# A change to a kernel

A Trainium2 kernel in Tile for eight cores. Each change is traced through the code before it is run; then its result is given, and at the end why.

## The reference

~~~python
import numpy as np
import jax
import jax.numpy as jnp
def _softmax(x, axis=-1):
    return jax.nn.softmax(x, axis=axis)
def _gelu(x):
    return jax.nn.gelu(x, approximate=True)
def _silu(x):
    return jax.nn.silu(x)
def _sigmoid(x):
    return jax.nn.sigmoid(x)
def _layernorm(x, axis=-1, eps=1e-05):
    m = jnp.mean(x, axis=axis, keepdims=True)
    v = jnp.var(x, axis=axis, keepdims=True)
    return (x - m) / jnp.sqrt(v + eps)
def _scatter_add(tgt, idx, src, axis=0):
    return tgt.at[idx].add(src)
def _segment_sum(src, seg, n):
    return jax.ops.segment_sum(src, seg, n)
kernel_name = 'mk_seq_postln_d1_jaxref_r2_810fc7'
def setup_float32(seed: int=0):
    np.random.seed(seed)
    _w = jnp.asarray
    def _L0_attn_setup():
        import jax, jax.numpy as jnp
        import numpy as np
        NUM_HEADS = 16
        key = jax.random.key(0)
        kx, kq, kk, kv = jax.random.split(key, 4)
        N, S, D = (2, 2048, 512)
        scale = 1.0 / np.sqrt(D)
        x = jax.random.normal(kx, (N, S, D), dtype=jnp.float32)
        Wq = jax.random.normal(kq, (D, D), dtype=jnp.float32) * scale
        Wk = jax.random.normal(kk, (D, D), dtype=jnp.float32) * scale
        Wv = jax.random.normal(kv, (D, D), dtype=jnp.float32) * scale
        return {'x': x, 'Wq': Wq, 'Wk': Wk, 'Wv': Wv}
    _L0_attn_in = _L0_attn_setup()
    def _L0_ffn_setup():
        import jax, jax.numpy as jnp
        import numpy as np
        MAX_VAL = 100.0
        key = jax.random.key(0)
        k1, k2, k3 = jax.random.split(key, 3)
        B, S, D_IN, D_OUT = (4, 4096, 512, 512)
        x = jax.random.normal(k1, (B, S, D_IN), dtype=jnp.float32)
        weights = jax.random.normal(k2, (D_OUT, D_IN), dtype=jnp.float32)
        scale = jnp.ones((D_OUT,), dtype=jnp.float32)
        bias = jax.random.normal(k3, (D_OUT,), dtype=jnp.float32)
        return {'x': x, 'weights': weights, 'scale': scale, 'bias': bias}
    _L0_ffn_in = _L0_ffn_setup()
    _d = {'L0_attn_x': _L0_attn_in['x'], 'L0_attn_Wq': _L0_attn_in['Wq'], 'L0_attn_Wk': _L0_attn_in['Wk'], 'L0_attn_Wv': _L0_attn_in['Wv'], 'L0_ffn_weights': _L0_ffn_in['weights'], 'L0_ffn_scale': _L0_ffn_in['scale'], 'L0_ffn_bias': _L0_ffn_in['bias']}
    _x0 = _d['L0_attn_x']
    _d['L0_attn_x'] = jax.random.normal(jax.random.fold_in(jax.random.key(0), 1), (4, 2048, 512), dtype=_x0.dtype)
    del _x0
    return _d
def reference_float32(L0_attn_x, L0_attn_Wq, L0_attn_Wk, L0_attn_Wv, L0_ffn_weights, L0_ffn_scale, L0_ffn_bias):
    def _L0_attn_ref(x, Wq, Wk, Wv):
        import jax, jax.numpy as jnp
        import numpy as np
        NUM_HEADS = 16
        N, S, D = x.shape
        H = NUM_HEADS
        hd = D // H
        q = (x @ Wq.T).reshape(N, S, H, hd).transpose(0, 2, 1, 3)
        k = (x @ Wk.T).reshape(N, S, H, hd).transpose(0, 2, 1, 3)
        v = (x @ Wv.T).reshape(N, S, H, hd).transpose(0, 2, 1, 3)
        energy = jnp.einsum('nhqd,nhkd->nhqk', q, k)
        attn = jax.nn.softmax(energy / jnp.sqrt(jnp.float32(hd)), axis=3)
        out = jnp.einsum('nhql,nhld->nhqd', attn, v)
        return out.transpose(0, 2, 1, 3).reshape(N, S, D)
    def _L0_ffn_ref(x, weights, scale, bias):
        import jax, jax.numpy as jnp
        import numpy as np
        MAX_VAL = 100.0
        w = (weights >= 0.0).astype(x.dtype) * 2.0 - 1.0
        y = jnp.einsum('bsi,oi->bso', x, w)
        y = y * scale + bias
        y = jnp.clip(y, -MAX_VAL, MAX_VAL)
        return y
    x = L0_attn_x
    x = _layernorm(x + _L0_attn_ref(x, L0_attn_Wq, L0_attn_Wk, L0_attn_Wv), axis=-1)
    x = _layernorm(x + _L0_ffn_ref(x, L0_ffn_weights, L0_ffn_scale, L0_ffn_bias), axis=-1)
    return x
_drawn_inputs = setup_float32
def setup_float32(seed=0):
    import zlib
    import numpy as np
    out = dict(_drawn_inputs(seed))
    spreads = {'L0_ffn_scale': (1.0, 0.2)}
    factors = {}
    for name, (base, spread) in spreads.items():
        noise = np.random.default_rng([zlib.crc32(name.encode()), seed]).standard_normal(out[name].shape)
        drawn = base * np.exp(spread * noise) if base else spread * noise
        out[name] = jnp.asarray(drawn.astype(out[name].dtype))
    for name, factor in factors.items():
        out[name] = (out[name] * factor).astype(out[name].dtype)
    return out
def setup_inputs():
    return {k: jnp.asarray(v).astype(jnp.bfloat16) for k, v in setup_float32(0).items()}
def reference(**inputs):
    out = reference_float32(**{k: v.astype(jnp.float32) for k, v in inputs.items()})
    return jax.tree.map(lambda v: v.astype(jnp.bfloat16), out)
~~~

## The kernel

This version passes the check below. Parts that the changes do not touch are left out, as marked.

~~~python
# ... lines 1 to 9 stand in the diff
    nc = tc.nc
    bf = mybir.dt.bfloat16
    f32 = mybir.dt.float32
    ACT = mybir.ActivationFunctionType
    ALU = mybir.AluOpType
    ET = mybir.EngineType
    PSUM = bass.MemoryType.PSUM
    x = ins["L0_attn_x"]
    Wq, Wk, Wv = ins["L0_attn_Wq"], ins["L0_attn_Wk"], ins["L0_attn_Wv"]
    Wf, fs, fb = ins["L0_ffn_weights"], ins["L0_ffn_scale"], ins["L0_ffn_bias"]
    out = outs[0]
    out_rows = out[:, :, :].rearrange("n s d -> (n s) d").rearrange("(r t p) d -> t p r d", r=8, p=128)
    of = out[:, :, :].rearrange("n s d -> (n s) d")
    scale = 1.0 / (32.0 ** 0.5)
    xf = x[:, :, :].rearrange("n s d -> (n s) d")
    pid = nc.sync.partition_id()
    own = nc.sync.snap(pid * 1024)
    oth = nc.sync.snap((pid // 2) * 2048 + ((pid + 1) % 2) * 1024)
    import contextlib
    with contextlib.ExitStack() as es:
# ... lines 30 to 37 stand in the diff
        WfT = const.tile([128, 4, 512], bf, name="WfT")
        xTs = [const.tile([128, 8, 512], bf, name=f"xT{j}") for j in range(2)]
        xT = [xTs[j // 2][:, 4 * (j % 2):4 * (j % 2) + 4, :] for j in range(4)]
        KT = const.tile([128, 4, 2048], bf, name="KT")
        QT = const.tile([128, 4, 1024], bf, name="QT")
# ... lines 43 to 49 stand in the diff
        ident = const.tile([128, 128], bf, name="ident")
        sel = const.tile([128, 4], bf, name="sel")
        ones = const.tile([128, 32], bf, name="ones")
        rall = const.tile([128, 128], f32, name="rall")
        mhalf = const.tile([128, 4], f32, name="mhalf")
        epst = const.tile([128, 1], f32, name="epst")
        nc.scalar.preload_act_table_set("natural_log_exp_and_others")
        nc.sync.dma_start(out=w0[0], in_=Wk[0:128, :])
        nc.sync.dma_start(out=w0[1], in_=Wq[0:128, :])
        nc.sync.dma_start(out=xr[:, 0:4, :], in_=xf[bass.ds(own, 512), :].rearrange("(t p) d -> p t d", p=128))
        nc.sync.dma_start(out=w0[2], in_=Wv[0:128, :])
        def load_wT(dst, src, r0, r1):
            for c in range(4):
                nc.sync.dma_start_transpose(dst[:, c, r0:r1], src[r0:r1, c * 128:(c + 1) * 128])
        def load_xT(ck):
            base = own if ck < 2 else oth
            for c in range(4):
                nc.sync.dma_start_transpose(xT[ck][:, c, :],
                                            xf[bass.ds(base + (ck % 2) * 512, 512), c * 128:(c + 1) * 128])
# ... lines 69 to 75 left out
        nc.sync.dma_start(out=xr[:, 4:8, :], in_=xf[bass.ds(own + 512, 512), :].rearrange("(t p) d -> p t d", p=128))
        warm = const.tile([128, 256], bf, name="warm")
        nc.vector.memset(warm[:], 0.0)
        nc.gpsimd.memset(ident[:], 0.0)
        nc.gpsimd.affine_select(out=ident[:], in_=ident[:], compare_op=ALU.not_equal, fill=1.0,
# ... lines 81 to 84 left out
        nc.gpsimd.memset(sel[:], 0.0)
        nc.gpsimd.affine_select(out=sel[:], in_=sel[:], compare_op=ALU.not_equal, fill=1.0,
# ... lines 87 to 93 left out
        def later(fn):
            late.append(fn)
        def run_late():
            while late:
                late.pop(0)()
        late2 = []
        def later2(fn):
            late2.append(fn)
        def run_late2():
            run_late()
            while late2:
                late2.pop(0)()
        def misc(shape=(128, 512)):
            run_late()
            return psO.tile(list(shape), f32, name="misc", tag="misc")
        def proj_K(g, ck, ps=None):
            p = ps if ps is not None else misc()
            for c in range(4):
                nc.tensor.matmul(p[:, :], lhsT=WkT[:, c, g * 128:(g + 1) * 128], rhs=xT[ck][:, c, :],
                                 start=(c == 0), stop=(c == 3))
            later(lambda: nc.vector.tensor_copy(KT[:, g, ck * 512:(ck + 1) * 512], p[:, :]))
        def proj_Q(g, j, act=False, ps=None):
            p = ps if ps is not None else misc()
            for c in range(4):
                nc.tensor.matmul(p[:, :], lhsT=WqT[:, c, g * 128:(g + 1) * 128], rhs=xT[j][:, c, :],
                                 start=(c == 0), stop=(c == 3))
            if act:
                nc.scalar.copy(QT[:, g, j * 512:(j + 1) * 512], p[:, :])
            else:
                later(lambda: nc.vector.tensor_copy(QT[:, g, j * 512:(j + 1) * 512], p[:, :]))
        def proj_V(g, ck):
            p = misc((128, 4, 128))
            for i in range(4):
                for c in range(4):
                    nc.tensor.matmul(p[:, i, :], lhsT=xT[ck][:, c, i * 128:(i + 1) * 128],
                                     rhs=WvT[:, c, g * 128:(g + 1) * 128],
                                     start=(c == 0), stop=(c == 3), skip_group_check=True)
            later(lambda: nc.vector.tensor_copy(V[:, ck * 4:(ck + 1) * 4, g * 128:(g + 1) * 128], p[:]))
        def prep_ffn(c):
            t = work.tile([128, 512], bf, name="wsgn", tag="wsgn")
            nc.vector.tensor_scalar(t[:], WfT[:, c, :], scalar1=0.0, scalar2=2.0, op0=ALU.is_ge, op1=ALU.mult)
            nc.vector.scalar_tensor_tensor(WfT[:, c, :], t[:], -1.0, scb[:], op0=ALU.add, op1=ALU.mult)
        units = []
        ustart = []
        for bi, (g, q0, qn) in enumerate(BLOCKS):
            m = 512 // qn
            ustart.append(len(units))
            for kg in range(16 // m):
                for h in range(4):
                    units.append((bi, g, kg, h, q0, qn, m))
        ustart.append(len(units))
# ... lines 145 to 162 stand in the diff
                for u in range(s, e):
                    bi, g, kg, h, q0, qn, m = units[u]
                    if k >= m:
                        continue
                    kt = kg * m + k
                    nc.tensor.matmul(t[:, u - s, k * qn:(k + 1) * qn],
                                     lhsT=KT[32 * h:32 * h + 32, g, kt * 128:(kt + 1) * 128],
                                     rhs=QT[32 * h:32 * h + 32, g, q0:q0 + qn],
# ... lines 171 to 177 stand in the diff
                nc.scalar.activation(ring[:, a % RING:a % RING + (b - a), :], t[:, a - s:b - s, :], ACT.Exp, scale=scale)
                a = b
        def emit_PV(s, e):
# ... lines 181 to 188 stand in the diff
                    bi, g, kg, h, q0, qn, m = units[u]
                    if k >= m:
                        continue
                    kt = kg * m + k
                    pv = pvt[bi][0]
                    nc.tensor.matmul(pv[32 * h:32 * h + 32, 0:qn],
                                     lhsT=V[:, kt, g * 128 + h * 32:g * 128 + h * 32 + 32],
                                     rhs=ring[:, u % RING, k * qn:(k + 1) * qn],
                                     start=(kt == 0), stop=(kt == 15), skip_group_check=True)
        def emit_add(o):
            bi, g, kg, h, q0, qn, m = units[o * 8]
            r0 = (o * 8) % RING
            if o * 8 + 8 == n_units:
                return None
            pa = work.tile([128, 2048], bf, name="pa", tag="pa", bufs=2)
            if m == 1:
                nc.vector.tensor_tensor(pa[:].rearrange("p (a b) -> p a b", a=4), ring[:, r0:r0 + 4, :],
                                        ring[:, r0 + 4:r0 + 8, :], op=ALU.add)
            else:
                nc.vector.tensor_tensor(pa[:].rearrange("p (a b) -> p a b", a=8), ring[:, r0:r0 + 8, 0:256],
                                        ring[:, r0:r0 + 8, 256:512], op=ALU.add)
            return pa
        def emit_sum(o, pa):
            bi, g, kg, h, q0, qn, m = units[o * 8]
            sm = pvt[bi][1]
            n_o = (16 // m) * 4 // 8
            oo = o - ustart[bi] // 8
            if pa is None:
                todo = []
                for a in range(2):
                    for k in range(m):
                        todo.append([ring[:, (o * 8 + a * 4 + hh) % RING, k * qn:(k + 1) * qn] for hh in range(4)])
            elif m == 1:
                todo = [[pa[:, hh * 512:(hh + 1) * 512] for hh in range(4)]]
            else:
                parts = 256 // qn
                todo = []
                for a in range(2):
                    for k in range(parts):
                        todo.append([pa[:, (a * 4 + hh) * 256 + k * qn:(a * 4 + hh) * 256 + (k + 1) * qn] for hh in range(4)])
            for i, row in enumerate(todo):
                for hh in range(4):
                    nc.tensor.matmul(sm[32 * hh:32 * hh + 32, 0:qn], lhsT=ones[:], rhs=row[hh],
                                     start=(oo == 0 and i == 0), stop=(oo == n_o - 1 and i == len(todo) - 1),
                                     skip_group_check=True)
        def group_evac(bi, g, q0, qn, act=False):
            pv, sm = pvt.pop(bi)
            aT = work.tile([128, 512], bf, name="aT", tag="aT", bufs=2)
            sT = work.tile([128, 512], bf, name="sT", tag="sT", bufs=2)
            nc.vector.tensor_scalar(sT[:, 0:qn], sm[:, 0:qn], scalar1=1e38, scalar2=None, op0=ALU.min)
            if act:
                nc.scalar.copy(aT[:, 0:qn], pv[:, 0:qn])
# ... lines 241 to 267 stand in the diff
                                  in1=xr[:, t0:t0 + nt, g * 128:(g + 1) * 128], op=ALU.add)
            later(fin)
        def ln_stats(src, tag, act=False):
            nt = len(src)
            mv = work.tile([128, 4, 2], f32, name="mv" + tag, tag="mv" + tag)
            for t in range(nt):
                st = work.tile([128, 6], f32, name="st", tag="st")
                nc.vector.bn_stats(st[:], src[t])
                nc.vector.bn_aggr(mv[:, t, :], st[:])
            rs = work.tile([128, 4], f32, name="rs" + tag, tag="rs" + tag)
            if act:
                lv = work.tile([128, 4], f32, name="lv" + tag, tag="lv" + tag)
                nc.scalar.activation(lv[:, 0:nt], mv[:, 0:nt, 1], ACT.Ln, bias=epst[:, 0:1])
                nc.scalar.activation(rs[:, 0:nt], lv[:, 0:nt], ACT.Exp, scale=-0.5)
                return mv, rs
            nc.gpsimd.tensor_scalar(rs[:, 0:nt], mv[:, 0:nt, 1], scalar1=1e-5, scalar2=None, op0=ALU.add)
            nc.gpsimd.tensor_tensor(out=rs[:, 0:nt], in0=rs[:, 0:nt], in1=mhalf[:, 0:nt], op=ALU.pow)
# ... lines 285 to 288 left out
        evs = [xTs[0], xTs[1], Wqk] + [const.tile([128, 8, 514 if t == 4 else 512], bf, name=f"ev{t}") for t in range(5)]
        for e in evs[3:]:
            nc.gpsimd.memset(e[:], 0.0)
        evs = [evs[3], evs[4], evs[5], evs[6], evs[0], evs[1], evs[2], evs[7]]
# ... lines 293 to 299 left out
        def ln1_apply(t, eng):
            hb[t] = work.tile([128, 512], bf, name="hb", tag="hb", bufs=4)
            ln_apply(hb[t][:], xr[:, t, :], *l1.pop(t), 0, eng)
        def h_tr(t, alloc=misc, act=False):
            p = alloc((128, 4, 128))
            for c in range(4):
                nc.tensor.matmul(p[:, c, :], lhsT=hb[t][:, c * 128:(c + 1) * 128], rhs=ident[:], start=True, stop=True,
                                 skip_group_check=True)
            hT[t] = work.tile([128, 4, 128], bf, name="hT", tag="hT", bufs=2)
            if act:
                nc.scalar.copy(hT[t][:], p[:, :, :])
            else:
                later(lambda: nc.vector.tensor_copy(hT[t][:], p[:, :, :]))
        def ffn(t, alloc=misc, eng=None):
            p = alloc((128, 512))
# ... lines 315 to 317 left out
            def fin():
                y = work.tile([128, 512], f32, name="y", tag="y", bufs=2)
                nc.vector.tensor_scalar(y[:], p[:, :], scalar1=100.0, scalar2=-100.0, op0=ALU.min, op1=ALU.max)
                h2[t] = work.tile([128, 512], f32, name="h2", tag="h2", bufs=3)
                (eng or nc.gpsimd).tensor_tensor(out=h2[t][:], in0=y[:], in1=hb[t][:], op=ALU.add)
            later(fin)
# ... lines 324 to 327 left out
        def open_cc():
            cm = tc.collective(replica_groups=[list(range(8))], shared_outs=[e[:] for e in evs], sems=8)
            ccs["cc"] = ces.enter_context(cm)
        def check_range():
            fo = work.tile([128, 514], bf, name="fo7", tag="fo7", bufs=1)
            mx = work.tile([128, 2], f32, name="mx", tag="mx", bufs=1)
# ... lines 334 to 339 left out
        def send(t, eng):
            cc = ccs["cc"]
            last = t == 7
            fo = guard["fo"] if last else work.tile([128, 512], bf, name="fo", tag="fo", bufs=3)
            ln_apply(fo[:, 0:512], h2[t][:], *l2.pop(t), 0, eng)
            for arm in tc.SwitchCoreId([ET.Pool]):
                rank = arm.logical % 8
                home = arm.logical - rank
                phys = [logical_to_physical_core_id(home + r, arm.node_id_4, trn_type="TRN2") for r in range(8)]
                masks = [get_dma_mask_from_physical(p, phys[0]) for p in phys]
                pa = PhysicalAddress.from_phys(phys[0], node_id=arm.node_id_4)
                cc.remote_dma(evs[t][:, rank, :], fo[:], remote_sem=cc.sems[t], pid=pa.pnc, routing_id=pa.rid,
                              dma_engine_mask=masks[rank])
                if rank == 0:
                    cc.wait_inc(cc.sems[t], sum(bin(m).count("1") for m in masks), acquire=[evs[t][:]])
            nc.sync.dma_start(out=out_rows[t], in_=evs[t][:, :, 0:512])
        fill = []
        chains = []
# ... lines 358 to 400 stand in the diff
                                 skip_group_check=True)
            def tr4(ps, srcs):
                for i, sr in enumerate(srcs):
                    nc.tensor.matmul(ps[:, i * 128:(i + 1) * 128], lhsT=sr, rhs=ident[:],
# ... lines 405 to 426 stand in the diff
                nc.vector.tensor_copy(WvT[:, :, 0:128], as4(m0[:]))
            at(0, lambda: (wv0(), proj_V(0, 0)))
            for i, fn in enumerate([lambda: proj_K(0, 1), lambda: proj_V(0, 1), lambda: proj_K(0, 2),
# ... lines 430 to 463 stand in the diff
                        n = shape[1] * shape[2]
                        return p[:, 0:n].rearrange("p (a b) -> p a b", a=shape[1])
# ... lines 466 to 474 stand in the diff
                         lambda t: ln2_stats(t, True), lambda t: send(t, nc.vector)]
                act = [(ch[1], ch[2]) for ch in chains] + [(q0 // 128, 0)]
                while act:
                    nxt = []
                    for t, k in act:
                        steps[k](t)
                        run_late()
                        if k + 1 < len(steps):
                            nxt.append((t, k + 1))
                    act = nxt
                    if "fo" not in guard:
                        check_range()
            n_it = (len(chunks) + 1) // 2
            next_pv = 0
            gi = 0
            pas = []
            it = 0
            while gi < len(BLOCKS) or fill:
# ... lines 493 to 499 stand in the diff
                if it > 0 and gi < len(BLOCKS):
                    for o in pas:
                        emit_sum(*o)
                    pas = []
                    if next_pv == ustart[gi + 1]:
                        g, q0, qn = BLOCKS[gi]
                        st = {}
# ... lines 507 to 525 stand in the diff
                        e = min(avail // 4 * 4, ustart[gi + 1])
                        if e > next_pv:
                            emit_PV(next_pv, e)
# ... lines 529 to 534 stand in the diff
        i32 = mybir.dt.int32
        fl = work.tile([128, 1], bf, name="fl", tag="fl", bufs=1)
        nc.vector.tensor_reduce(fl[:], evs[7][:, :, 512:513].rearrange("p r f -> p (r f)"),
                                axis=mybir.AxisListType.X, op=ALU.max)
        pf = psO.tile([128, 512], f32, name="misc", tag="misc")
        nc.tensor.matmul(pf[0:1, 0:1], lhsT=fl[:], rhs=ones[:, 0:1], start=True, stop=True)
        fi = work.tile([1, 1], i32, name="fi", tag="fi", bufs=1)
        nc.vector.tensor_scalar(fi[:], pf[0:1, 0:1], scalar1=1.0, scalar2=None, op0=ALU.min)
# ... lines 543 to 560 stand in the diff
                    p = ps("misc")
# ... lines 562 to 572 stand in the diff
                        p = ps("misc")
                        for c in range(4):
                            nc.tensor.matmul(p[:], lhsT=fT[1][:, c, g * 128:(g + 1) * 128], rhs=xT[ck][:, c, :],
                                             start=(c == 0), stop=(c == 3))
                        nc.vector.tensor_copy(KT[:, g, ck * 512:(ck + 1) * 512], p[:])
                        p = ps("misc")
                        for c in range(4):
                            nc.tensor.matmul(p[:], lhsT=xT[ck][:, c, g * 128:(g + 1) * 128], rhs=fT[2][:, c, :],
                                             start=(c == 0), stop=(c == 3))
                        nc.vector.tensor_copy(V[:, 4 * ck + g, :], p[:])
                for hf in range(2):
                    for j in range(2):
                        for g in range(4):
                            p = ps("misc")
                            for c in range(4):
                                nc.tensor.matmul(p[:], lhsT=fT[0][:, c, g * 128:(g + 1) * 128],
                                                 rhs=xT[2 * hf + j][:, c, :], start=(c == 0), stop=(c == 3))
                            nc.vector.tensor_copy(QT[:, g, j * 512:(j + 1) * 512], p[:])
                    with tc.For_i(0, 8, 1) as i:
                        qc = work.tile([128, 4, 128], bf, name="aT", tag="aT", bufs=2)
                        nc.vector.tensor_copy(qc[:], QT[:, :, bass.ds(i * 128, 128)])
                        rows = work.tile([128, 512], f32, name="y", tag="y", bufs=2)
                        for h in range(16):
                            g, r = h // 4, 32 * (h % 4)
                            sa, sb = ps("SA"), ps("SB")
                            for ck in range(4):
                                nc.tensor.matmul((sa[:, ck, :] if ck < 3 else sb[:, 0, :]),
                                                 lhsT=qc[r:r + 32, g, :], rhs=KT[r:r + 32, g, ck * 512:(ck + 1) * 512],
                                                 start=True, stop=True, skip_group_check=True)
                            m3 = work.tile([128, 4], f32, name="m3", tag="rsa")
                            nc.vector.tensor_reduce(m3[:, 0:1], sa[:].rearrange("p a b -> p (a b)"),
                                                    axis=mybir.AxisListType.X, op=ALU.max)
                            nc.vector.tensor_reduce(m3[:, 1:2], sb[:, 0, :], axis=mybir.AxisListType.X, op=ALU.max)
                            nc.vector.tensor_tensor(out=m3[:, 2:3], in0=m3[:, 0:1], in1=m3[:, 1:2], op=ALU.max)
                            nc.vector.tensor_scalar(m3[:, 3:4], m3[:, 2:3], scalar1=-scale, scalar2=None, op0=ALU.mult)
                            pe = work.tile([128, 2048], bf, name="pa", tag="pa", bufs=2)
                            nc.scalar.activation(pe[:, 0:1536], sa[:].rearrange("p a b -> p (a b)"), ACT.Exp,
                                                 scale=scale, bias=m3[:, 3:4])
                            nc.scalar.activation(pe[:, 1536:2048], sb[:, 0, :], ACT.Exp, scale=scale, bias=m3[:, 3:4])
# ... lines 612 to 618 stand in the diff
                                pT = work.tile([128, 512], bf, name="sT", tag="sT", bufs=2)
                                nc.vector.tensor_copy(pT[:], p[:])
                                for k in range(4):
                                    nc.tensor.matmul(o[:, 0:32], lhsT=pT[:, k * 128:(k + 1) * 128],
                                                     rhs=V[:, 4 * k4 + k, h * 32:(h + 1) * 32],
                                                     start=(k4 == 0 and k == 0), stop=(k4 == 3 and k == 3))
                            nc.vector.tensor_scalar(rows[:, h * 32:(h + 1) * 32], o[:, 0:32], scalar1=sm2[:, 1:2],
# ... lines 626 to 632 stand in the diff
                        tr4(p, [hbf[:, c * 128:(c + 1) * 128] for c in range(4)])
                        hTf = work.tile([128, 512], bf, name="hT", tag="hT", bufs=2)
                        nc.vector.tensor_copy(hTf[:], p[:])
                        p = ps("misc")
                        nc.tensor.matmul(p[:], lhsT=orow[:], rhs=brow[:], start=True, stop=False)
                        for c in range(4):
                            nc.tensor.matmul(p[:], lhsT=hTf[:, c * 128:(c + 1) * 128], rhs=WfT[:, c, :], start=False,
                                             stop=(c == 3))
                        yy = work.tile([128, 512], f32, name="y", tag="y", bufs=2)
                        nc.vector.tensor_scalar(yy[:], p[:], scalar1=100.0, scalar2=-100.0, op0=ALU.min, op1=ALU.max)
                        hq = work.tile([128, 512], f32, name="h2", tag="h2", bufs=3)
                        nc.vector.tensor_tensor(out=hq[:], in0=yy[:], in1=hbf[:], op=ALU.add)
                        ff = work.tile([128, 512], bf, name="fo", tag="fo", bufs=3)
                        ln_apply(ff[:], hq[:], *ln_stats([hq[:]], "b", True), 0, nc.vector)
                        nc.sync.dma_start(out=of[bass.ds(b * 2048 + hf * 1024 + i * 128, 128), :], in_=ff[:])
~~~

## The check

Each version is built for the chip and then run in the instruction-level simulator with its race detector on. The run must end, and the outputs must be finite and agree with the reference within bounds. A version can fail by a data race, a semaphore race, a deadlock, NaN or inf, wrong values, a read of memory that it has not written, or a refusal by the build. The simulator fills memory that was never written with NaN and refuses most reads of bytes that still belong to an earlier tile. Tile gives a tile its slot at its first write; tiles of one tag take their slots in the order in which the code first writes them, while other ready work may be reordered; a deadlock over slots is found when the kernel is built.

## Change 1, to the kernel above

~~~diff
--- before.py
+++ after.py
@@ -1,9 +1,11 @@
 from concourse import mybir, bass
 from concourse.libnrt import PhysicalAddress, get_dma_mask_from_physical, logical_to_physical_core_id
 N_CORES = 8
-BLOCKS = [(0, 0, 512), (0, 512, 512), (1, 0, 512), (1, 512, 512), (2, 0, 512), (3, 0, 512),
-          (2, 512, 256), (3, 512, 256), (2, 768, 256), (3, 768, 128), (3, 896, 128)]
-RING = 32
+BLOCKS = [(0, 0, 512), (0, 512, 256), (0, 768, 256), (1, 0, 256), (1, 256, 256), (1, 512, 256),
+          (2, 0, 256), (2, 256, 256), (3, 0, 256), (3, 256, 256), (1, 768, 256), (2, 512, 256),
+          (3, 512, 256), (2, 768, 256), (3, 768, 128), (3, 896, 128)]
+RING = 24
+SW = 15
 def input_shard_spec():
     return {}
 def kernel(tc, ins, outs):
@@ -30,8 +32,11 @@
         ces = es.enter_context(contextlib.ExitStack())
         const = es.enter_context(tc.tile_pool(name="const", bufs=1))
         work = es.enter_context(tc.tile_pool(name="work", bufs=3))
-        psS = es.enter_context(tc.tile_pool(name="psS", bufs=1, space=PSUM))
+        psA = es.enter_context(tc.tile_pool(name="psA", bufs=1, space=PSUM))
+        p1s = contextlib.ExitStack()
+        psB = {"w": 2}
         psO = es.enter_context(tc.tile_pool(name="psO", bufs=1, space=PSUM))
+        psB["p"] = p1s.enter_context(tc.tile_pool(name="psB1", bufs=1, space=PSUM))
         Wqk = const.tile([128, 8, 512], bf, name="Wqk")
         WqT, WkT = Wqk[:, 0:4, :], Wqk[:, 4:8, :]
         WvT = const.tile([128, 4, 512], bf, name="WvT")
@@ -43,7 +48,7 @@
         V = const.tile([128, 16, 512], bf, name="V")
         ring = const.tile([128, RING, 512], bf, name="ring")
         xr = const.tile([128, 8, 512], bf, name="xr")
-        w0 = [ring[:, 24 + i, :] for i in range(3)]
+        w0 = [ring[:, 16 + i, :] for i in range(3)]
         scb = const.tile([128, 512], bf, name="scb")
         brow = const.tile([128, 512], bf, name="brow")
         orow = const.tile([128, 128], bf, name="orow")
@@ -145,18 +150,22 @@
         n_units = len(units)
         chunks = []
         s = 0
-        sz = 3
         while s < n_units:
-            e = min(s + sz, n_units)
-            chunks.append((s, e))
-            s = e
-            sz = 5 - sz
+            for sz in (3, 2 if len(chunks) < 2 * SW else 3):
+                e = min(s + sz, n_units)
+                chunks.append((s, e))
+                s = e
+        uit = {}
+        for ci, (a, b) in enumerate(chunks):
+            for u in range(a, b):
+                uit[u] = ci // 2
         S_tiles = {}
         pvt = {}
         def emit_S(ci):
             s, e = chunks[ci]
-            big = ci % 2 == 0
-            t = psS.tile([128, 3 if big else 2, 512], f32, name="SA" if big else "SB", tag="SA" if big else "SB")
+            if s == e:
+                return
+            t = bank(ci % 2)
             S_tiles[ci] = t
             mm = max(units[u][6] for u in range(s, e))
             for k in range(mm):
@@ -171,7 +180,7 @@
                                      start=True, stop=True, skip_group_check=True)
         def emit_exp(ci):
             s, e = chunks[ci]
-            t = S_tiles.pop(ci)
+            t = S_tiles.pop(ci, None)
             a = s
             while a < e:
                 b = min(e, (a // RING + 1) * RING)
@@ -181,8 +190,11 @@
             for u in range(s, e):
                 bi, g, kg, h, q0, qn, m = units[u]
                 if kg == 0 and h == 0:
-                    pvt[bi] = (psO.tile([128, 512], f32, name="pv", tag="pv"),
-                                    psO.tile([128, 512], f32, name="sm", tag="sm"))
+                    acc = psO.tile([128, 512], f32, name="acc", tag="acc")
+                    if qn == 512:
+                        pvt[bi] = (acc[:, :], psB["p"].tile([128, 512], f32, name="sm", tag="sm")[:, :])
+                    else:
+                        pvt[bi] = (acc[:, 0:256], acc[:, 256:512])
             mm = max(units[u][6] for u in range(s, e))
             for k in range(mm):
                 for u in range(s, e):
@@ -241,27 +253,25 @@
             else:
                 nc.vector.tensor_copy(aT[:, 0:qn], pv[:, 0:qn])
             return aT, sT
-        def group_rows(bi, g, q0, qn, aT, sT, alloc=misc):
+        def rows_sum(bi, qn, sT, p):
             nt = qn // 128
-            p = alloc((128, 4, 4))
             for t in range(nt):
-                nc.tensor.matmul(p[:, t, :], lhsT=sT[:, t * 128:(t + 1) * 128], rhs=sel[:], start=True, stop=True,
+                nc.tensor.matmul(p[:, t * 4:t * 4 + 4], lhsT=sT[:, t * 128:(t + 1) * 128], rhs=sel[:], start=True, stop=True,
                                  skip_group_check=True)
             rc0 = sum(b[2] // 32 for b in BLOCKS[:bi])
             rc = rall[:, rc0:rc0 + nt * 4].rearrange("p (t h) -> p t h", t=nt)
-            later(lambda: nc.vector.reciprocal(rc, p[:, 0:nt, :]))
+            later(lambda: nc.vector.reciprocal(rc, p[:, 0:nt * 4].rearrange("p (t h) -> p t h", t=nt)))
             return rc
-        def group_rows2(bi, g, q0, qn, aT, rc, alloc=misc):
+        def rows_val(bi, g, q0, qn, aT, rc, p):
             nt = qn // 128
-            p = alloc((128, 4, 128))
             for t in range(nt):
-                nc.tensor.matmul(p[:, t, :], lhsT=aT[:, t * 128:(t + 1) * 128], rhs=ident[:], start=True, stop=True,
-                                 skip_group_check=True)
+                nc.tensor.matmul(p[:, t * 128:(t + 1) * 128], lhsT=aT[:, t * 128:(t + 1) * 128], rhs=ident[:], start=True,
+                                 stop=True, skip_group_check=True)
             t0 = q0 // 128
             def fin():
                 an = work.tile([128, 4, 128], f32, name="an", tag="an", bufs=2)
                 nc.vector.tensor_tensor(an[:, 0:nt, :].rearrange("p t (h e) -> p t h e", h=4),
-                                        p[:, 0:nt, :].rearrange("p t (h e) -> p t h e", h=4),
+                                        p[:, 0:nt * 128].rearrange("p (t h e) -> p t h e", t=nt, h=4),
                                         rc.unsqueeze(3).to_broadcast([128, nt, 4, 32]), op=ALU.mult)
                 eng = nc.vector if bi == len(BLOCKS) - 1 else nc.gpsimd
                 eng.tensor_tensor(out=xr[:, t0:t0 + nt, g * 128:(g + 1) * 128], in0=an[:, 0:nt, :],
@@ -358,43 +368,47 @@
         STAGES = [
             (0, 1, lambda t: later2(lambda: ln1_stats(t))),
             (0, 2, lambda t: later2(lambda: ln1_apply(t, nc.vector))),
-            (1, 1, lambda t: h_tr(t)),
+            (2, 1, lambda t: h_tr(t)),
             (1, 2, lambda t: ffn(t)),
             (0, 1, lambda t: later2(lambda: ln2_stats(t))),
             (0, 1, lambda t: later2(lambda: send(t, nc.vector))),
         ]
-        def at(it, fn, light=False):
-            fill.append((it, len(fill), fn, light))
-        def run_fill(it, heavy=1):
+        def at(it, fn, kind=1):
+            fill.append((it, len(fill), fn, kind))
+        def run_fill(it, slot):
             fill.sort(key=lambda z: (z[0], z[1]))
-            keep = []
-            todo = []
+            free = [1]
+            def ok(kind):
+                if kind == 0:
+                    return slot == 1
+                if free[0] and (slot == 1 or kind == 2):
+                    free[0] = 0
+                    return True
+                return False
+            todo, keep = [], []
             for f in fill:
-                if f[0] <= it and (f[3] or heavy > 0):
-                    todo.append(f[2])
-                    heavy -= not f[3]
-                else:
-                    keep.append(f)
+                (todo if f[0] <= it and ok(f[3]) else keep).append(f)
             fill[:] = keep
-            for fn in todo:
-                fn()
+            for f in todo:
+                f[2]()
             for ch in list(chains):
                 due, t, k = ch
-                hv, gap, fn = STAGES[k]
-                if due > it or (hv and heavy <= 0):
+                kind, gap, fn = STAGES[k]
+                if due > it or not ok(kind):
                     continue
-                heavy -= hv
                 fn(t)
                 ch[0], ch[2] = it + gap, k + 1
                 if ch[2] == len(STAGES):
                     chains.remove(ch)
         def bank(i):
-            if i < 3:
-                return psS.tile([128, 3, 512], f32, name="SA", tag="SA")
-            return psS.tile([128, 2, 512], f32, name="SB", tag="SB")
+            if i == 0:
+                return psA.tile([128, 3, 512], f32, name="SA", tag="SA")
+            return psB["p"].tile([128, psB["w"], 512], f32, name="SB", tag="SB")
         with tc.manual_schedule(engines={ET.PE, ET.Activation, ET.DVE}):
             def po(tag):
                 return psO.tile([128, 512], f32, name=tag, tag=tag)
+            def sm1():
+                return psB["p"].tile([128, 512], f32, name="sm", tag="sm")
             wm = po("misc")
             for i in range(22):
                 nc.tensor.matmul(wm[:, 0:256], lhsT=warm[:, 0:128], rhs=warm[:, 0:256], start=True, stop=True,
@@ -405,22 +419,22 @@
                                      start=True, stop=True, skip_group_check=True)
             def as4(ps):
                 return ps.rearrange("p (c d) -> p c d", c=4)
-            p = po("pv")
+            p = po("acc")
             tr4(p, [w0[0][:, c * 128:(c + 1) * 128] for c in range(4)])
             nc.vector.tensor_copy(WkT[:, :, 0:128], as4(p[:]))
-            p = po("sm")
+            p = sm1()
             tr4(p, [w0[1][:, c * 128:(c + 1) * 128] for c in range(4)])
             nc.scalar.copy(WqT[:, :, 0:128], as4(p[:]))
-            spots = [bank(0)[:, 0, :], bank(3)[:, 0, :], po("misc"), po("pv")]
+            spots = [bank(0)[:, 0, :], bank(1)[:, 0, :], po("misc"), po("acc")]
             for c in range(4):
                 tr4(spots[c], [xr[:, t, c * 128:(c + 1) * 128] for t in range(4)])
                 if c % 2 == 0:
                     nc.vector.tensor_copy(xT[0][:, c, :], spots[c][:, :])
                 else:
                     nc.scalar.copy(xT[0][:, c, :], spots[c][:, :])
-            proj_K(0, 0, ps=po("sm"))
+            proj_K(0, 0, ps=sm1())
             run_late()
-            proj_Q(0, 0, act=True, ps=bank(3)[:, 0, :])
+            proj_Q(0, 0, act=True, ps=bank(1)[:, 0, :])
             def wv0():
                 m0 = misc()
                 tr4(m0, [w0[2][:, c * 128:(c + 1) * 128] for c in range(4)])
@@ -430,34 +444,35 @@
                                     lambda: proj_V(0, 2), lambda: proj_K(0, 3), lambda: proj_V(0, 3),
                                     lambda: proj_Q(0, 1)]):
                 at([1, 3, 4, 6, 7, 9, 11][i], fn)
-            first = {1: 2, 2: 4, 3: 5}
-            second = {1: 3, 2: 6, 3: 7}
+            first = {1: 3, 2: 6, 3: 8}
+            second = {1: 5, 2: 11, 3: 12}
+            it_cc = uit[ustart[10]] + 2
             order = []
             for g in range(1, 4):
                 u0 = ustart[first[g]]
-                order.append((u0 / 5 - 3, lambda g=g: proj_Q(g, 0)))
-                order.append((min(ustart[second[g]] / 5 - 3, 72), lambda g=g: proj_Q(g, 1)))
+                order.append((uit[u0] - 3, lambda g=g: proj_Q(g, 0)))
+                order.append((min(uit[ustart[second[g]]] - 3, it_cc - 4), lambda g=g: proj_Q(g, 1)))
                 for ck in range(4):
-                    order.append(((u0 + 16 * ck) / 5 - 2.5, lambda g=g, ck=ck: proj_K(g, ck)))
-                    order.append(((u0 + 16 * ck) / 5 - 1.5, lambda g=g, ck=ck: proj_V(g, ck)))
+                    order.append((uit[u0 + 8 * ck] - 2.5, lambda g=g, ck=ck: proj_K(g, ck)))
+                    order.append((uit[u0 + 8 * ck] - 0.5, lambda g=g, ck=ck: proj_V(g, ck)))
             order.sort(key=lambda z: z[0])
             slot = 10.0 ** 9
             for dl, fn in reversed(order):
-                slot = min(slot - 1.5, dl)
+                slot = min(slot - 1.1, dl)
                 at(int(slot), fn)
             for c in range(4):
-                at(66 + 2 * c, lambda c=c: later2(lambda: prep_ffn(c)), True)
-            at(78, open_cc, True)
+                at(uit[ustart[8]] + 2 * c, lambda c=c: later2(lambda: prep_ffn(c)), 0)
+            at(it_cc, open_cc, 0)
             def tail(st):
                 g, q0, qn = BLOCKS[-1]
                 cnt = [0]
                 def alloc(shape):
                     cnt[0] += 1
-                    tg = ["pv", "SA", "sm", "SB", "misc"][cnt[0] % 5]
+                    tg = ["acc", "SA", "misc", "SB"][cnt[0] % 4]
                     if tg == "SA":
                         p = bank(0)[:, 0, :]
                     elif tg == "SB":
-                        p = bank(3)[:, 0, :]
+                        p = bank(1)[:, 0, :]
                     else:
                         p = po(tg)
                     if len(shape) == 3:
@@ -466,9 +481,9 @@
                     return p
                 bi = len(BLOCKS) - 1
                 run_late2()
-                rc = group_rows(bi, g, q0, qn, st["a"], st["s"], alloc)
+                rc = rows_sum(bi, qn, st["s"], alloc((128, 512)))
                 run_late()
-                group_rows2(bi, g, q0, qn, st["a"], rc, alloc)
+                rows_val(bi, g, q0, qn, st["a"], rc, alloc((128, 512)))
                 run_late()
                 steps = [lambda t: ln1_stats(t, True), lambda t: ln1_apply(t, nc.vector),
                          lambda t: h_tr(t, alloc, True), lambda t: ffn(t, alloc, nc.vector),
@@ -493,7 +508,7 @@
                 if 2 * it < len(chunks):
                     emit_S(2 * it)
                     emit_exp(2 * it)
-                run_fill(it)
+                run_fill(it, 1)
                 if 2 * it + 1 < len(chunks):
                     emit_S(2 * it + 1)
                     emit_exp(2 * it + 1)
@@ -507,19 +522,30 @@
                         run_late()
                         st["a"], st["s"] = group_evac(gi, g, q0, qn, act=gi == len(BLOCKS) - 1)
                         def r1(bi=gi, g=g, q0=q0, qn=qn, st=st):
-                            st["r"] = group_rows(bi, g, q0, qn, st["a"], st["s"])
+                            st["r"] = rows_sum(bi, qn, st["s"], misc())
                         def r2(bi=gi, g=g, q0=q0, qn=qn, st=st):
-                            group_rows2(bi, g, q0, qn, st["a"], st["r"])
+                            rows_val(bi, g, q0, qn, st["a"], st["r"], misc())
+                        def r12(bi=gi, g=g, q0=q0, qn=qn, st=st):
+                            p = misc()
+                            rc = rows_sum(bi, qn, st["s"], p[:, 256:512])
+                            rows_val(bi, g, q0, qn, st["a"], rc, p[:, 0:256])
                         if gi == len(BLOCKS) - 1:
                             gi += 1
                             tail(st)
                             break
-                        at(it + 1, r1)
-                        at(it + 2, r2)
+                        if gi == 0:
+                            p1s.close()
+                            psB["p"] = es.enter_context(tc.tile_pool(name="psB2", bufs=1, space=PSUM))
+                            psB["w"] = 3
+                            assert it == SW - 1
+                            at(it + 1, r1, 2)
+                            at(it + 2, r2, 2)
+                        else:
+                            at(it + 1, r12, 2)
                         if g == 3:
                             t0, nt = q0 // 128, qn // 128
                             for t in range(nt):
-                                chains.append([it + (5 if nt == 4 else 3) + 3 * t, t0 + t, 0])
+                                chains.append([it + 3 + 3 * t, t0 + t, 0])
                         gi += 1
                     else:
                         avail = chunks[min(2 * it - 1, len(chunks) - 1)][1]
@@ -529,6 +555,7 @@
                         for o in range(next_pv // 8, e // 8):
                             pas.append((o, emit_add(o)))
                         next_pv = e
+                run_fill(it, 2)
                 run_late2()
                 it += 1
         ces.close()
@@ -543,18 +570,15 @@
         flag = nc.values_load(fi[0:1, 0:1], min_val=0, max_val=1)
         with tc.If(flag > 0):
             def ps(tag):
-                if tag == "SA":
-                    return psS.tile([128, 3, 512], f32, name="SA", tag="SA")
-                if tag == "SB":
-                    return psS.tile([128, 2, 512], f32, name="SB", tag="SB")
+                if tag in ("SA", "SB"):
+                    return bank(0 if tag == "SA" else 1)
                 return psO.tile([128, 512], f32, name=tag, tag=tag)
             def tr4(p, srcs):
                 for i, sr in enumerate(srcs):
                     nc.tensor.matmul(p[:, i * 128:(i + 1) * 128], lhsT=sr, rhs=ident[:], start=True, stop=True,
                                      skip_group_check=True)
-            nat = ring[:, 12:16, :]
-            xrow = ring[:, 16:32, :]
-            fT = [ring[:, 4 * i:4 * i + 4, :] for i in range(3)]
+            nat = evs[1][:, 4:8, :]
+            fT = [evs[0][:, 0:4, :], evs[0][:, 4:8, :], evs[1][:, 0:4, :]]
             for W, dst in zip((Wq, Wk, Wv), fT):
                 nc.sync.dma_start(out=nat, in_=W[:, :].rearrange("(t p) d -> p t d", p=128))
                 for c in range(4):
@@ -562,11 +586,12 @@
                     tr4(p, [nat[:, t, c * 128:(c + 1) * 128] for t in range(4)])
                     nc.vector.tensor_copy(dst[:, c, :], p[:])
             with tc.For_i(0, 4, 1) as b:
-                nc.sync.dma_start(out=xrow, in_=xf[bass.ds(b * 2048, 2048), :].rearrange("(t p) d -> p t d", p=128))
+                for hf in range(2):
+                    nc.sync.dma_start(out=evs[2 + hf][:], in_=xf[bass.ds(b * 2048 + hf * 1024, 1024), :].rearrange("(t p) d -> p t d", p=128))
                 for ck in range(4):
                     for c in range(4):
                         p = ps("misc")
-                        tr4(p, [xrow[:, 4 * ck + t, c * 128:(c + 1) * 128] for t in range(4)])
+                        tr4(p, [evs[2 + ck // 2][:, 4 * (ck % 2) + t, c * 128:(c + 1) * 128] for t in range(4)])
                         nc.vector.tensor_copy(xT[ck][:, c, :], p[:])
                 for ck in range(4):
                     for g in range(4):
@@ -612,7 +637,7 @@
                             sm2 = work.tile([128, 2], f32, name="sm2", tag="lvb")
                             nc.vector.tensor_reduce(sm2[:, 0:1], pe[:], axis=mybir.AxisListType.X, op=ALU.add)
                             nc.vector.reciprocal(sm2[:, 1:2], sm2[:, 0:1])
-                            o = ps("pv")
+                            o = ps("acc")
                             for k4 in range(4):
                                 p = ps("misc")
                                 tr4(p, [pe[:, (4 * k4 + k) * 128:(4 * k4 + k + 1) * 128] for k in range(4)])
@@ -626,7 +651,7 @@
                                                     scalar2=None, op0=ALU.mult)
                         hp = work.tile([128, 512], f32, name="h2", tag="h2", bufs=3)
                         nc.vector.tensor_tensor(out=hp[:], in0=rows[:],
-                                                in1=xrow[:, bass.ds(i + hf * 8, 1), :].rearrange("p a d -> p (a d)"), op=ALU.add)
+                                                in1=evs[2 + hf][:, bass.ds(i, 1), :].rearrange("p a d -> p (a d)"), op=ALU.add)
                         hbf = work.tile([128, 512], bf, name="hb", tag="hb", bufs=4)
                         ln_apply(hbf[:], hp[:], *ln_stats([hp[:]], "a", True), 0, nc.vector)
                         p = ps("misc")
~~~

### Trace

1. Hunks in order.
 - `BLOCKS`: 16 blocks, one of 512 queries, thirteen of 256, two of 128. `RING` goes from 32 to 24, and `SW = 15` is new.
 - Pools: psA (SA), psO (misc, acc), and psB1 (SB 2 banks, sm), later replaced by psB2 (SB 3 banks).
 - `w0` moves to ring slots 16 to 18.
 - Chunk sizes are 3/2, then 3/3. `emit_S` uses `bank`.
 - pv and sm of a 256 or 128 block become two halves of one `acc` tile.
 - `rows_sum`/`rows_val` receive `p`; `r12` shares one misc tile.
 - `run_fill` gets kinds and two slots. Deadlines come from `uit`.
 - `p1s.close()` sits at block 0's evacuation, with an assert.
 - The fallback uses evs[0..3] instead of ring slots.

2. PSUM banks. psA holds 3, psO has misc and acc for 2, and psB1 has SB 2 plus sm 1. The sum is 8. After the close, psB2 has SB 3, again 8. psB1 is opened last, so closing it first keeps stack order.

3. Does `assert it == SW - 1` hold? Trips 0 to 14 emit 5 units each. `avail` at trip it is 5·it, and `e` is `avail // 4 * 4`: 4, 8, 12, 20, 24, 28, 32, 40, 44, 48, 52, 60, 64 at it = 1..13. So next_pv is 64 = `ustart[1]` at it = 14, and 14 = SW-1. Chunks 28 and 29 have been consumed by `emit_exp` and block 0's sm read by `group_evac` before the close. Chunk 29 is the last of width 2; chunk 31 takes 3 into the wider SB. It holds.

4. Is RING = 24 deep enough? From it = 14, units written are W(it) = 6·it - 9. Units 64, 96, 128, 160 end blocks, evacuated at it = 14, 20, 25, 31. At it = 32, W = 183 while the first unread unit is 160, so 23 slots are live. Generally W two trips before an evacuation exceeds the block end by at most 5, and 5 + 18 = 23. Inside a block the lag is at most 12 + 3 + 4 = 19. At the end, total units are 64 + 13·32 + 2·16 = 512; at it = 85, W = 501 against 480, which is 21. No unread unit is overwritten.

5. `w0` at slots 16 to 18: unit 16 is first written at it = 3, and `wv0` reads `w0[2]` at it = 0. Ordered in the code, so Tile's tracking covers it.

6. Are KT, QT and V written before use? Group 1 first appears at unit 128, it = 23; its K deadlines are 20.5, 22.5, 23.5, 24.5 for use at 23, 25, 26, 27. `r12` can take slot 2, so a projection is held back at most briefly. Last `proj_Q` is capped at `it_cc - 4` = 59, and `open_cc` is at 63, before xT and Wqk become receive buffers. The first send falls near 67. `rall` needs 4096/32 = 128 columns, its exact width.

7. `r12`: sums go to `p[:, 256:512]` and values to `p[:, 0:256]`, both as lone matmuls with start and stop. Nothing accumulates, so clearing bits harms nothing. The DVE readers are queued in `late` and follow.

8. The shared `acc` bank. The new line is `pvt[bi] = (acc[:, 0:256], acc[:, 256:512])`: 512 fp32 is exactly one 2 KiB bank. `emit_PV` writes `pv[32 * h:32 * h + 32, 0:qn]` with `start=(kt == 0)`; `emit_sum` writes `sm[32 * hh:32 * hh + 32, 0:qn]` with `start=(oo == 0 and i == 0, ...)`. Both touch the same four quadrants of the same bank. Can two accumulation groups be open together there?

9. Order for block 1 (units 64 to 95, m = 2). At it = 15, avail is 75 and e is 72: `emit_PV(64, 72)` covers kg 0 and 1, so kt = 0..3 for every h. The kt = 0 matmul clears and the rest add. `emit_add(8)` joins `pas`. At it = 16 `emit_sum` runs first: oo = 0 and i = 0 issue start=True into columns 256:512 of each quadrant. Then `emit_PV(72, 80)` issues kt = 4..7 with start=False.

10. What does that start do? The Trainium skill (PSUM — Partial Sum Buffer) states that a `first_mm` matmul clears the written bits over the whole 2 KiB bank for the quadrants it writes, whichever bytes it writes, while data stays. So the pv bits for columns 0:256 become clear. The kt = 4 matmul finds them clear and overwrites the sum of kt = 0..3. The same page says a second open group's first matmul in one bank × quadrant does this with no error raised.

11. Could something close it? `skip_group_check=True` suppresses a check rather than changing flags. No memset of acc and no altered start condition appears in the diff. Block 0 is exempt because its sm has its own bank. Before the change pv and sm were separate tiles, hence separate banks. Blocks 1 to 15 all take the shared branch. The last block, m = 4, has the same order: PV of its first units precedes the first `emit_sum`. PE issue order fixes the sequence on every schedule.

12. Size of the effect. For block 1, four of 16 key tiles vanish from pv while sm still counts all keys after its own start. The attention output loses about a quarter of its terms. It is an average over 2048 keys, small beside the residual x, so the final relative error is perhaps one to several percent; the check's bounds are not printed. Values stay finite.

13. Fallback: evs[0..3] are ev0 to ev3 after reordering, all [128, 8, 512]; `nat` and `fT` are disjoint quarters. xT is evs[4] and evs[5]. No overlap among them.

14. Tail: `alloc` cycles four tags, SA first, then misc, SB, acc; each reader is emitted by `run_late` in the same step. No slot cycle shows in the printed order.

15. Forecast: the pv partial sums erased by the sm group's start come first and are certain on every schedule. Nothing refuses, races or hangs in the lines traced. Wrong finite values are expected, with the remaining doubt lying in whether the loss exceeds the tolerance.

Verdict before the run: it gives wrong values (chance of passing: 20 in 100).

### Result

The version gave wrong values.

~~~text
AssertionError: relative error 3.245787e-02 > 2e-2
assert 0.03245786521117006 < 0.02
~~~

## Trying a fix

Steps 8 to 11 found it. The relative error, 3.245787e-02 against the bound 2e-2, is the loss step 12 sized: `emit_sum` restarts a bank that `emit_PV` already opened. The sum group needs no start of its own in a shared `acc`; block 0's separate `sm` still does.

~~~diff
--- before.py
+++ after.py
@@ -242,5 +242,6 @@
                 for hh in range(4):
                     nc.tensor.matmul(sm[32 * hh:32 * hh + 32, 0:qn], lhsT=ones[:], rhs=row[hh],
-                                     start=(oo == 0 and i == 0), stop=(oo == n_o - 1 and i == len(todo) - 1),
+                                     start=(qn == 512 and oo == 0 and i == 0),
+                                     stop=(oo == n_o - 1 and i == len(todo) - 1),
                                      skip_group_check=True)
         def group_evac(bi, g, q0, qn, act=False):
~~~

In blocks 1 to 15 each quadrant is now cleared once, by `emit_PV` at kt = 0, one trip before the first `emit_sum`. The first sum matmul then finds clear bits in columns 256 onward and overwrites; later ones add, and pv keeps all 16 key tiles. No tile or space changes. The risks are a refusal of a group that opens without start, and a smaller value fault hidden by this one; the earlier run reached finite outputs without a race. Chance of passing: 90 in 100.

The patched version passed the check.

The pass confirms that the shared bank was the whole of the failure in the simulator; the patched version was not run on a chip. The patch cures the fault and gives up nothing: banks, tiles and order stay. "the loss step 12 sized" is too generous: its quarter of the terms fits only block 1, and block 14 loses twelve of 16. No other printed place needs the same change, since `r12` accumulates nothing.

## Why change 1 failed

The deciding rule is on the Trainium skill's PSUM page: a first matmul clears the written bits of the whole bank in the quadrants it writes, not only of its columns. Before the change pv and sm were separate tiles, each with a bank of its own, so neither start reached the other's bits. By that page a chip computes the same wrong sums in the failing version.

The trace in hindsight. The trace's forecast was right. Steps 8 to 10 decided it.

Step 11 is false in "The last block, m = 4, has the same order" as far as it implies a loss. At it = 88 `avail` is 512, so `emit_PV(496, 512)` issues all sixteen units before the first `emit_sum`; no pv matmul follows and nothing is lost there.

Step 12 is false in "loses about a quarter of its terms" for the whole output. Only block 1 loses four of 16; block 2 issues units 96 to 107 first and loses six, and block 14 issues 480 to 491 and loses twelve.

Step 3's "Chunk 29 is the last of width 2" holds for the SB tile, not for the count of units: the last chunk, 175, also takes two units, 510 and 511. Nothing turns on it.

Step 14 is false in "each reader is emitted by `run_late`" for `h_tr`: the tail calls it with `act` true, so it emits its `nc.scalar.copy` itself, right after the matmuls. Nothing turns on it either.

The result settles the tolerance doubt: 3.2% against 2%.

To carry over. When a change merges two accumulators into one PSUM bank, check each group's start flag against the other's open span, since a start clears the written bits of the whole bank in its quadrants.
